# A change to a kernel

A Trainium2 kernel in raw Bass. Each change is traced through the code before it is run; then its result is given, and at the end why.

## The inputs

From the reference program:

~~~python
kernel_name = 'mk_gnn_preln_d1_gnn_r8_f1d2cb'
_drawn_inputs = setup_inputs
def setup_inputs(seed: int=0):
    np.random.seed(seed)
    _w = jnp.asarray
    def _rec_inputs():
        import jax
        import jax.numpy as jnp
        _gk = jax.random.key(seed)
        x = -0.000202 + 1 * jax.random.normal(jax.random.fold_in(_gk, 1), (6250, 128), jnp.float32)
        src = jax.random.randint(jax.random.fold_in(_gk, 2), (100000,), 0, 6250, jnp.int32)
        dst = jax.random.randint(jax.random.fold_in(_gk, 3), (100000,), 0, 6250, jnp.int32)
        _o = jnp.argsort(dst, stable=True)
        src = src[_o]
        dst = dst[_o]
        edge_attr_128 = -8.16379e-05 + 0.999858 * jax.random.normal(jax.random.fold_in(_gk, 12), (100000, 128), jnp.float32)
        return (x, src, dst, edge_attr_128)
    x, src, dst, edge_attr_128 = _rec_inputs()
    def _L0_gnn_setup():
        import jax, jax.numpy as jnp
        import numpy as np
        N_NODES = 6250
        N_EDGES = 100000
        NODE_DIM = 128
        EDGE_DIM = 128
        OUT_FEATS = 128
        key = jax.random.key(seed)
        k1, k2, k3, k4, k5, k6 = jax.random.split(key, 6)
        node_features = jax.random.normal(k1, (N_NODES, NODE_DIM), dtype=jnp.float32)
        edge_features = jax.random.normal(k2, (N_EDGES, EDGE_DIM), dtype=jnp.float32)
        src = jax.random.randint(k3, (N_EDGES,), 0, N_NODES, dtype=jnp.int32)
        dst = jax.random.randint(k4, (N_EDGES,), 0, N_NODES, dtype=jnp.int32)
        in_dim = 2 * NODE_DIM + EDGE_DIM
        W = jax.random.normal(k5, (OUT_FEATS, in_dim), dtype=jnp.float32) / np.sqrt(in_dim)
        b = jax.random.normal(k6, (OUT_FEATS,), dtype=jnp.float32) * 0.01
        return {'node_features': node_features, 'edge_features': edge_features, 'src': src, 'dst': dst, 'W': W, 'b': b}
    _L0_gnn_all = _L0_gnn_setup()
    _L0_gnn_in = {k: v for k, v in _L0_gnn_all.items() if k in ('W', 'b')}
    del _L0_gnn_all
    return {'x': x, 'src': src, 'dst': dst, 'edge_attr_128': edge_attr_128, 'L0_gnn_W': _L0_gnn_in['W'], 'L0_gnn_b': _L0_gnn_in['b']}
def setup_inputs(seed=0):
    import zlib
    import numpy as np
    out = dict(_drawn_inputs(seed))
    spreads = {}
    factors = {'L0_gnn_b': 25.993}
    for name, (base, spread) in spreads.items():
        noise = np.random.default_rng([zlib.crc32(name.encode()), seed]).standard_normal(out[name].shape)
        drawn = base * np.exp(spread * noise) if base else spread * noise
        out[name] = jnp.asarray(drawn.astype(out[name].dtype))
    for name, factor in factors.items():
        out[name] = (out[name] * factor).astype(out[name].dtype)
    return out
~~~

## The kernel

This version passes the check below. Parts that the changes do not touch are left out, as marked.

~~~python
from contextlib import ExitStack
import concourse.bass as bass
import concourse.mybir as mybir
FP32, BF16, FP16, I32 = mybir.dt.float32, mybir.dt.bfloat16, mybir.dt.float16, mybir.dt.int32
ALU = mybir.AluOpType
ACT = mybir.ActivationFunctionType
AX = mybir.AxisListType
ds = bass.ds
P = 128
N, E, F = 6250, 100000, 128
EPS = 1e-5
NT = -(-N // P)
NLAST = N - (NT - 1) * P
CHUNKS = [(0, 8), (8, 16), (16, 24), (24, 32), (32, 40), (40, 46), (46, NT)]
# ... lines 15 to 18 left out
J = 5
SUB = P * J
ROW = 2 * SUB
TPR = ROW // P
ROWS = E // ROW
# ... lines 24 to 27 left out
SPS = 6
STEPS = E // SUB // SPS
SUBS = STEPS * SPS
COUNTED = tuple(3 - i % 2 for i in range(STEPS))
ORDER = {3: (0, 3, 1, 4, 2, 5), 2: (2, 0, 3, 1, 4, 5)}
CT = max(COUNTED) * J
TILES = [k * J for k in COUNTED]
# ... lines 35 to 41 stand in the diff
WMID, CMID = (WIN - 1) / 2, (CW - 1) / 2
HI = 50
HALF = HI // 2 * CW
PARTS = 3
NC = {15: 140, 10: 98}
SLACK = 15
# ... lines 48 to 50 left out
assert all((CLEARED_AT + 1) * (CW - 1) < v for v in CLEAR.values())
NPACK = 8
SUB_MID, SUB_SLACK = 200, 55
ESLOTS = 5
GSLOTS = 5
# ... lines 56 to 63 stand in the diff
APPLY = [min(max(NT * PARTS * (k - APPLY_FROM) // (APPLY_TO - APPLY_FROM), 0), NT * PARTS) for k in range(SPS * J + 1)]
COUNTS = [[min(n * k // COUNTS_TO, n) for k in range(SPS * J + 1)] for n in TILES]
GW = 448
GWINS = -(-N // GW)
GP, GJ = 125, 5
GSTEPS = E // (GP * GJ)
GPARTS = [(v, min(v + 5, GWINS)) for v in range(0, GWINS, 5)]
assert 5 * GSTEPS * GJ * 16 < 2 ** 16
# ... lines 72 to 82 stand in the diff
    with ctx:
        def sb(name, shape, dt):
            return ctx.enter_context(nc.sbuf_tensor(name, shape, dt))
        def sem(name):
            return ctx.enter_context(nc.semaphore(name))
        h_dram = nc.dram_tensor("h_table", [N, PARTS * F], BF16, kind="Internal").ap()
# ... lines 89 to 95 stand in the diff
        gathered = sb("gathered", [P, GSLOTS, J, PARTS * F], BF16)
        gather_idx = sb("gather_idx", [P, GATHERS, J], I32)
        hot = sb("hot", [P, HOTS, J, WIN], FP32)
        hot_code = sb("hot_code", [P, CHOTS, 2 * HALF], BF16)
        hot_lo = sb("hot_lo", [P, CHOTS, P], BF16)
        rel_t = sb("rel_t", [P, ROWS * TPR], FP32)
        code_t = sb("code_t", [P, ROWS * TPR], FP32)
        lo_t = sb("lo_t", [P, ROWS * TPR], FP32)
# ... lines 104 to 110 stand in the diff
        w_in = sb("w_in", [P, 3 * F], FP32)
        wt = sb("wt", [P, 3, F], FP32)
        b_all = sb("b_all", [P, F], FP32)
        eps = sb("eps", [P, 1], FP32)
        stats = sb("stats", [P, NT, 6], FP32)
# ... lines 116 to 127 left out
        tail_edges = stats[0:TP, :, :].rearrange("p t k -> p (t k)")[:, 0:TJ * F]
        tail_rows = w_in[0:TP, :].bitcast(BF16).rearrange("p (j f) -> p j f", j=TJ)
        lent = counts_flat[:, :].bitcast(FP32)
        rel_sub = lent[0:ROWS, 0:ROW]
        iota_i = lent[:, ROW:ROW + 2 * HALF].bitcast(I32)
# ... lines 133 to 139 stand in the diff
        mv = early[:, 0:2 * NT].rearrange("p (t k) -> p t k", k=2)
        std, rstd, shift = (early[:, k * NT:(k + 1) * NT] for k in (2, 3, 4))
        dst_f, src_f = (edge_rows[0:ROWS, 2 * k:2 * k + 2, :].rearrange("p b n -> p (b n)") for k in range(2))
        dst_i, src_i, lo_i = (v.bitcast(I32) for v in (dst_f, src_f, lo_f))
        count_ps = ctx.enter_context(nc.psum_tensor("count_ps", [P, 4, 512], FP32))
        win_ps = ctx.enter_context(nc.psum_tensor("win_ps", [P, 2, 512], FP32))
        apply_ps = ctx.enter_context(nc.psum_tensor("apply_ps", [P, 512], FP32))
        turn_ps = ctx.enter_context(nc.psum_tensor("turn_ps", [P, 512], FP32))
# ... lines 148 to 152 left out
        x_in = [sem(f"x_in{c}") for c in range(NCH)]
        w_ld, ids_in, small_in = sem("w_ld"), sem("ids_in"), sem("small_in")
        zero_tail, consts = sem("zero_tail"), sem("consts")
        iota_done, eye = sem("iota_done"), sem("eye")
        mv_ready, std_ready, scale_ready, h_ready = (sem(n) for n in ("mv_ready", "std_ready", "scale_ready", "h_ready"))
# ... lines 158 to 165 stand in the diff
        ids_ready, ids_t, ids_copied = sem("ids_ready"), sem("ids_t"), sem("ids_copied")
        wt_ps, wt_ready = sem("wt_ps"), sem("wt_ready")
        flag_ps, flag_ready = sem("flag_ps"), sem("flag_ready")
        acc_zero = sem("acc_zero")
        edges_in = [sem(f"edges_in{k}") for k in range(ESLOTS)]
        idx_in = [sem(f"idx_in{k}") for k in range(2)]
        rows_in = [sem(f"rows_in{k}") for k in range(GSLOTS)]
        falls_ready, offs_ready = sem("falls_ready"), sem("offs_ready")
        hot_ready, subs_done = sem("hot_ready"), sem("subs_done")
        chot_ready, counted, cleared, copied, joined = (sem(n) for n in ("chot_ready", "counted", "cleared", "copied", "joined"))
        applied, subs_added, apply_added = sem("applied"), sem("subs_added"), sem("apply_added")
        gathers_begun = sem("gathers_begun")
        tail_in, tail_gathered, tail_hot_ready = sem("tail_in"), sem("tail_gathered"), sem("tail_hot_ready")
        tail_done, sums_ready = sem("tail_done"), sem("sums_ready")
        g_in = [sem(f"g_in{k}") for k in range(len(GPARTS))]
        g_rows = [sem(f"g_rows{k}") for k in range(len(GPARTS))]
# ... lines 182 to 189 stand in the diff
            return v[t0 * P:t1 * P, :].rearrange("(t p) f -> p t f", p=P)
        g_edges = edge_rows[0:GP, 0, :]
        g_gathered = gathered[0:GP, 0, :, :]
        g_idx = gather_idx[0:GP, GATHERS - 2, :]
        g_dst_i = gather_idx[0:GP, GATHERS - 1, :]
        g_dst = stats[0:GP, 0, 0:GJ]
        g_iota_f = lent[:, 0:GW]
        g_hots = lent[0:GP, GW:(1 + GJ) * GW].rearrange("p (j w) -> p j w", j=GJ)
        g_hots_bf = hot_code[0:GP, :, :].rearrange("p c w -> p (c w)")[:, 0:GJ * GW].rearrange("p (j w) -> p j w", j=GJ)
# ... lines 199 to 214 stand in the diff
            i, p = n // SPS, n % SPS
            s = ORDER[COUNTED[i]][p]
            return i * SPS + s, s >= COUNTED[i]
        def gather_of(n):
            i, p = n // SPS, n % SPS
# ... lines 220 to 230 left out
        def _(sp):
            for c in range(NCH):
                t0, t1 = CHUNKS[c]
                if c < NCH - 1:
                    sp.dma_start(h[:, t0:t1, :], x_tiles(x, t0, t1)).then_inc(x_in[c], 16)
                else:
                    sp.dma_start(h[:, t0:NT - 1, :], x_tiles(x, t0, NT - 1)).then_inc(x_in[c], 16)
                    sp.wait_ge(zero_tail, 1)
                    sp.dma_start(h[0:NLAST, NT - 1, :], x[(NT - 1) * P:N, :]).then_inc(x_in[c], 16)
            sp.dma_start(tail_dst[:, :], dst[TAIL0:E].rearrange("(p j) -> p j", j=TJ)).then_inc(small_in, 16)
            sp.dma_start(tail_idx[:, :], src[TAIL0:E].rearrange("(p j) -> p j", j=TJ)).then_inc(small_in, 16)
            sp.dma_start(tail_first[:, :], dst[TAIL0:TAIL0 + 1].rearrange("(a n) -> a n", a=1).to_broadcast([TP, 1])).then_inc(small_in, 16)
# ... lines 243 to 246 left out
            sp.dma_start(next_first[ROWS - 1:ROWS, :], dst[TAIL0:TAIL0 + 1].rearrange("(a n) -> a n", a=1)).then_inc(small_in, 16)
            def load_indices(i):
# ... lines 249 to 251 left out
                sp.dma_start(gather_idx[:, g0:g1, :], ids).then_inc(idx_in[i % 2], 16)
            for i in range(2):
                load_indices(i)
            for c in range(NCH):
                sp.wait_ge(parts_ready, c + 1)
                t0, t1 = CHUNKS[c][0], min(CHUNKS[c][1], NT - 1)
                sp.dma_start(h_dram[t0 * P:t1 * P, :].rearrange("(t p) n -> p t n", p=P),
                             parts[:, t0:t1, :, :].rearrange("p t a f -> p t (a f)")).then_inc(h_stored, 16)
            sp.dma_start(h_dram[(NT - 1) * P:N, :], parts[0:NLAST, NT - 1, :, :].rearrange("p a f -> p (a f)")).then_inc(h_stored, 16)
# ... lines 261 to 272 stand in the diff
                    sp.wait_ge(g_step, n + 1)
                    sp.dma_start(g_edges, edge[ds(e0, GP * GJ), :].rearrange("(p j) f -> p (j f)", j=GJ)).then_inc(g_in, 16)
                    sp.dma_start(g_idx, src[ds(e0, GP * GJ)].rearrange("(p j) -> p j", j=GJ)).then_inc(g_in, 16)
                    sp.dma_start(g_dst_i, dst[ds(e0, GP * GJ)].rearrange("(p j) -> p j", j=GJ)).then_inc(g_in, 16)
                for k, (v0, v1) in enumerate(GPARTS):
# ... lines 278 to 286 stand in the diff
                    if n >= ESLOTS:
                        sp.wait_ge(subs_done, n - ESLOTS + 1)
                    e0 = sub_at(n)[0] * SUB
                    sp.dma_start(edge_rows[:, n % ESLOTS, :], edge[e0:e0 + SUB, :].rearrange("(p j) f -> p (j f)", j=J)
# ... lines 291 to 308 stand in the diff
            pool.wait_ge(eye, 1)
            pool.affine_select(out=ident[:, :], in_=ident[:, :], compare_op=ALU.not_equal, fill=1.0, base=0,
                               pattern=[[-1, P]], channel_multiplier=1).then_inc(eye, 1)
            pool.iota(iota_i, pattern=[[1, 2 * HALF]], base=0, channel_multiplier=0).then_inc(iota_done, 1)
            pool.wait_ge(iota_done, 1)
            pool.tensor_scalar(iota_h[:, :], iota_i, -CMID, None, ALU.add).then_inc(iota_done, 1)
            pool.tensor_scalar(iota_f[:, :], iota_i[:, 0:WIN], -WMID, None, ALU.add).then_inc(iota_done, 1)
            pool.memset(acc[:, 0, :], 0.0).then_inc(acc_zero, 1)
            subs, tiles = (dst_f.rearrange("r (s n) -> r s n", n=n) for n in (SUB, P))
# ... lines 318 to 320 left out
            pool.tensor_scalar(first_sub[:, :], subs[:, :, 0], WMID, None, ALU.add).then_inc(pool_step, 1)
            pool.tensor_scalar(first_tile[:, :], tiles[:, :, 0], CMID, None, ALU.add).then_inc(pool_step, 1)
            pool.wait_ge(pool_step, 3)
            pool.tensor_tensor(rel_sub.rearrange("r (s n) -> r s n", n=SUB), subs,
                               first_sub[:, :].unsqueeze(2).to_broadcast([ROWS, 2, SUB]), ALU.subtract).then_inc(dst_rel, 1)
# ... lines 326 to 331 left out
            pool.tensor_tensor(src_f, src_f, dst_f, ALU.add).then_inc(ids_ready, 1)
# ... lines 333 to 348 left out
            with pool.Else():
                def gather_sub(g):
# ... lines 351 to 355 left out
                    if g >= GSLOTS:
                        pool.wait_ge(subs_done, gather_at[g - GSLOTS] + 1)
                        pool.sem_inc(gathers_begun, 1)
# ... lines 359 to 369 left out
        def _(act):
# ... lines 371 to 373 left out
            act.dma_start(b_all[:, :], b.rearrange("(a n) -> a n", a=1).to_broadcast([P, F])).then_inc(w_ld, 16)
# ... lines 375 to 377 left out
            def root(c):
                act.wait_ge(mv_ready, c + 1)
                tiles = slice(*CHUNKS[c])
                act.activation(std[:, tiles], mv[:, tiles, 1], ACT.Sqrt, bias=eps[:, 0:1]).then_inc(std_ready, 1)
            def second_part(c):
                act.wait_ge(res_ready, c + 1)
# ... lines 384 to 390 stand in the diff
                act.wait_ge(ids_t, n + 1)
                o = (rel_t, code_t, lo_t)[n // 2][:, 0:ROWS * TPR].rearrange("p (r c) -> p c r", c=TPR)[:, (n % 2) * J:(n % 2) * J + J, :]
                act.copy(o, ids_ps(n)[:, 0:J * ROWS].rearrange("p (c r) -> p c r", r=ROWS)).then_inc(ids_copied, 1)
            root(0)
            for c in range(NCH):
# ... lines 396 to 398 left out
                for t in range(*CHUNKS[c]):
                    last = act.activation(h[:, t, :], h[:, t, :], ACT.Relu, bias=shift[:, t:t + 1], scale=rstd[:, t:t + 1])
                last.then_inc(h_ready, 1)
                act.wait_ge(h_ready, c + 1)
                act.copy(parts[:, slice(*CHUNKS[c]), 0, :], h[:, slice(*CHUNKS[c]), :]).then_inc(hi_ready, 1)
# ... lines 404 to 407 left out
                for n in IDS_COPIED_AT.get(c, ()):
                    copy_ids(n)
            second_part(NCH - 1)
# ... lines 411 to 428 stand in the diff
                    return nc.values_load_multi_w_load_instructions(
                        packed[0:1, i, 3:3 + words], engines=[act.engine], min_val=0, max_val=2 ** 24 - 1,
                        skip_runtime_bounds_check_because="each is made of three numbers below 256")[1]
                def clear(i):
                    n = TILES[i]
                    act.activation(counts[:, i % 2, :, CLEAR[n]:NC[n]], eps[:, 0:1].unsqueeze(2).to_broadcast([P, HI, 2 * SLACK]),
                                   ACT.Copy, scale=0.0).then_inc(cleared, 1)
                def copy_counts(i, c, off):
# ... lines 437 to 444 left out
                    lo = 0 if c == 0 else 1
# ... lines 446 to 451 left out
                for i in range(STEPS):
                    words = words_next
                    for c in range(TILES[i]):
                        if c == CLEARED_AT:
                            clear(i)
# ... lines 457 to 464 stand in the diff
            def link(instruction):
                nonlocal steps
                steps += 1
                instruction.then_inc(dve_step, 1)
                dve.wait_ge(dve_step, steps)
            dve.memset(h[:, NT - 1:, :], 0.0).then_inc(zero_tail, 1)
# ... lines 471 to 473 left out
            def moments(c):
                dve.wait_ge(x_in[c], 16 if c < NCH - 1 else 32)
                for t in range(*CHUNKS[c]):
                    last = dve.bn_stats(stats[:, t, :], h[:, t, :])
                link(last)
                for t in range(*CHUNKS[c]):
                    last = dve.bn_aggr(mv[:, t, :], stats[:, t, :])
                last.then_inc(mv_ready, 1)
            def scales(c):
                tiles = slice(*CHUNKS[c])
                dve.wait_ge(std_ready, c + 1)
                link(dve.reciprocal(rstd[:, tiles], std[:, tiles]))
                dve.scalar_tensor_tensor(out=shift[:, tiles], in0=mv[:, tiles, 0], scalar=-1.0, in1=rstd[:, tiles],
                                         op0=ALU.mult, op1=ALU.mult).then_inc(scale_ready, 1)
# ... lines 488 to 496 left out
            def falls_in_rows():
# ... lines 498 to 504 left out
                dve.sem_inc(falls_ready, 1)
            def far_rows():
# ... lines 507 to 511 left out
                dve.scalar_tensor_tensor(out=outside[0:ROWS, 0:1], in0=worst[0:ROWS, 2:3], scalar=1.0 - CW,
                                         in1=worst[0:ROWS, 0:1], op0=ALU.add, op1=ALU.max).then_inc(outside_ready, 1)
            def far_steps():
                tiles = tile_base.rearrange("a (i t) -> a i t", t=SPS * J)
                dve.tensor_copy(packed[:, :, 0], tiles[:, :, 0])
                link(dve.tensor_tensor(offs, tiles, tiles[:, :, 0:1].to_broadcast([1, STEPS, SPS * J]), ALU.subtract))
# ... lines 518 to 523 stand in the diff
                                         op0=ALU.mult, op1=ALU.add)
                dve.scalar_tensor_tensor(out=packed[:, :, 2], in0=offs[:, :, 5 * J], scalar=256.0, in1=offs[:, :, 4 * J],
                                         op0=ALU.mult, op1=ALU.add)
                link(dve.scalar_tensor_tensor(out=part_packed[:, :, 3:8], in0=offs[:, :, 2:17:3], scalar=256.0, in1=offs[:, :, 1:16:3],
                                              op0=ALU.mult, op1=ALU.add))
                dve.scalar_tensor_tensor(out=packed[:, :, 1], in0=offs[:, :, 3 * J], scalar=65536.0, in1=part_packed[:, :, 1],
# ... lines 530 to 535 stand in the diff
                dve.sem_inc(outside_ready, 1)
                dve.sem_inc(offs_ready, 1)
            def far_tail():
                dve.tensor_copy(tail_rel[:, :], tail_dst[:, :])
                link(dve.tensor_copy(tail_first_f[:, :], tail_first[:, :]))
# ... lines 541 to 543 left out
                dve.sem_inc(outside_ready, 1)
            def third_part(c):
                dve.wait_ge(low_ready, c + 1)
                dve.tensor_copy(parts[:, slice(*CHUNKS[c]), 2, :], rest(c)).then_inc(parts_ready, 1)
# ... lines 548 to 560 left out
            link(dve.tensor_scalar(flag_f[:, :], flag_f[:, :], 0.25, None, ALU.is_gt))
            dve.tensor_copy(flag[:, :], flag_f[:, :]).then_inc(flag_ready, 1)
            third_part(NCH - 1)
            dve.wait_ge(flag_ready, 1)
            dve.wait_ge(acc_zero, 1)
# ... lines 566 to 579 stand in the diff
                for k, (v0, v1) in enumerate(GPARTS):
                    with dve.Fori(v0, v1) as v:
                        with dve.Fori(0, GSTEPS) as step:
# ... lines 583 to 587 left out
                            for j in range(GJ):
                                dve.tensor_scalar(g_hots[:, j, :], g_iota_f[0:GP, :], g_dst[:, j:j + 1], None, ALU.is_equal)
                                last = dve.tensor_scalar(g_hots_bf[:, j, :], g_iota_f[0:GP, :], g_dst[:, j:j + 1], None, ALU.is_equal)
                            last.then_inc(g_hot, 1)
                        dve.wait_ge(g_closed, v + 1)
                        dve.tensor_copy(acc[:, :, ds(v * GW, GW)], win_ps[:, :, 0:GW]).then_inc(g_saved, 1)
                        dve.tensor_scalar(g_iota_f, g_iota_f, float(GW), None, ALU.add).then_inc(g_dve, 1)
# ... lines 595 to 600 stand in the diff
                        dve.wait_ge(subs_done, n - HOTS + 1)
                    s = sub_at(n)[0]
                    dve.tensor_tensor(hot[:, n % HOTS, :, :], rel_t[:, s * J:(s + 1) * J].unsqueeze(2).to_broadcast([P, J, WIN]),
                                      iota_f[:, :].unsqueeze(1).to_broadcast([P, J, WIN]), ALU.is_equal).then_inc(hot_ready, 1)
# ... lines 605 to 614 left out
                def add_sub(n, base):
                    dve.wait_ge(subs_done, n + 1)
                    if n >= 1:
                        dve.wait_ge(subs_added, n)
                    m = (n + 1) // SPS - 1
                    if m >= 1:
                        dve.wait_ge(apply_added, m)
                    k = 2 if sub_at(n)[1] else 1
                    o = acc[:, 0:k, ds(base, WIN)]
                    dve.tensor_tensor(o, o, win_ps[:, n % 2, 0:k * WIN].rearrange("p (k w) -> p k w", k=k), ALU.add
                                      ).then_inc(subs_added, 1)
# ... lines 626 to 636 left out
                dve.tensor_tensor(tail_hot[:, :, :], tail_rel[:, :].unsqueeze(2).to_broadcast([TP, TJ, WIN]),
                                  iota_f[0:TP, :].unsqueeze(1).to_broadcast([TP, TJ, WIN]), ALU.is_equal).then_inc(tail_hot_ready, 1)
# ... lines 639 to 648 left out
                for i in range(STEPS):
                    sub_words, tile_words = words_next
                    step_base[i] = sub_words[0]
                    for p in range(SPS):
# ... lines 653 to 655 left out
                        for c in range(COUNTS[i][p * J], COUNTS[i][(p + 1) * J]):
                            if c > 0:
                                join(i, c, tile_words)
                            if TILE0[i] + c + CHOTS < TILE0[STEPS]:
                                count_hot(TILE0[i] + c + CHOTS)
                        if p == LOAD_AT and i + 1 < STEPS:
                            words_next = words_of(i + 1)
                        add_sub(n, nc.s_assert_within(sub_base(sub_words, ORDER[COUNTED[i]][p]), 0, N - 1,
# ... lines 664 to 671 stand in the diff
                dve.wait_ge(apply_added, STEPS)
# ... lines 673 to 693 stand in the diff
            pe.wait_ge(w_ld, 32)
            for k in range(3):
                last = pe.transpose(win_ps[:, 0, k * F:(k + 1) * F], w_in[:, k * F:(k + 1) * F], ident[:, :])
            last.then_inc(wt_ps, 1)
# ... lines 698 to 702 left out
            def residue(c):
                pe.wait_ge(hi_ready, c + 1)
                if c >= 2:
# ... lines 706 to 717 stand in the diff
                    pe.wait_ge(dst_rel, 1)
                    view = rel_sub[:, n * SUB:(n + 1) * SUB].rearrange("r (p j) -> r j p", j=J)
                else:
                    pe.wait_ge(ids_ready, 1)
                    at = (n % 2) * SUB
                    view = (src_f if n < 4 else lo_f)[:, at:at + SUB].rearrange("r (j p) -> r j p", p=P)
# ... lines 724 to 727 left out
                for j in range(J):
                    last = pe.transpose(ids_ps(n)[:, j * ROWS:(j + 1) * ROWS], view[:, j, :], eye_r)
                last.then_inc(ids_t, 1)
            pe.wait_ge(minus_ready, 1)
# ... lines 732 to 739 left out
            for k in range(3):
                last = pe.transpose(turn_ps[0:1, k * P:(k + 1) * P], outside[:, k:k + 1], ident[:, :])
            last.then_inc(flag_ps, 1)
            less_second(NCH - 1)
            pe.wait_ge(wt_ready, 1)
# ... lines 745 to 772 stand in the diff
                    pe.wait_ge(g_in, 48 * (m + 1))
                    pe.wait_ge(g_rows, 16 * GJ * (m + 1))
                    pe.wait_ge(g_hot, n + 1)
                    for j in range(GJ):
                        pe.matmul(win_ps[:, 0, 0:GW], g_edges[:, j * F:(j + 1) * F], g_hots[:, j, :], start=False, stop=False)
                        for m in range(PARTS):
                            last = pe.matmul(win_ps[:, 1, 0:GW], g_gathered[:, j, m * F:(m + 1) * F], g_hots_bf[:, j, :],
                                             start=False, stop=False)
                    last.then_inc(g_step, 1)
                pe.sem_inc(g_saved, 1)
                for part, (v0, v1) in enumerate(GPARTS):
                    with pe.Fori(v0, v1) as v:
# ... lines 785 to 788 left out
                            n = v * GSTEPS + step
                            products(n - v0 * GSTEPS, n, g_in[part], g_rows[part])
# ... lines 791 to 803 stand in the diff
                    if n >= 2:
                        pe.wait_ge(subs_added, n - 1)
                def open_rows(n):
                    g = gather_of(n)
                    pe.wait_ge(rows_in[g % GSLOTS], 16 * J * (g // GSLOTS + 1))
# ... lines 809 to 815 left out
                def count(k):
# ... lines 817 to 822 left out
                    for a in range(2):
                        last = pe.matmul(count_ps[:, 2 * (k % 2) + a, 0:HALF], hot_lo[:, k % CHOTS, :],
                                         hot_code[:, k % CHOTS, a * HALF:(a + 1) * HALF], start=True, stop=True)
                    last.then_inc(counted, 1)
# ... lines 827 to 831 left out
                def apply(i, m0, m1):
                    n = NC[TILES[i]]
                    for m in range(m0, m1):
                        last = pe.matmul(apply_ps[:, 0:n], parts[:, m // PARTS, m % PARTS, :], counts[:, i % 2, m // PARTS, 0:n],
                                         start=m == 0, stop=m == NT * PARTS - 1)
                    if m1 == NT * PARTS and m1 > m0:
                        last.then_inc(applied, 1)
                pe.wait_ge(parts_ready, NCH)
                pe.wait_ge(h_ready, NCH)
                for i in range(STEPS):
                    for p in range(SPS):
                        n = i * SPS + p
                        open_sub(n)
                        for j in range(J):
                            at = p * J + j
# ... lines 847 to 852 left out
                            if not sub_at(n)[1]:
                                last = edge_product(n, j)
                            elif j < 2:
                                for e in range(3 * j, 3 + 2 * j):
                                    last = edge_product(n, e)
                            else:
                                if j == 2:
                                    open_rows(n)
# ... lines 861 to 871 stand in the diff
                pe.wait_ge(tail_in, 16)
                pe.wait_ge(tail_gathered, 16 * TJ)
                for j in range(TJ):
                    pe.matmul(win_ps[:, 0, 0:WIN], tail_edges[:, j * F:(j + 1) * F], tail_hot[:, j, :], start=j == 0, stop=j == TJ - 1)
                for m in range(TJ * PARTS):
                    j, part = m // PARTS, m % PARTS
# ... lines 878 to 893 stand in the diff
    from concourse import bacc
    from concourse.bass_utils import run_bass_kernel_spmd
# ... lines 896 to 904 left out
~~~

## The check

Each version is built for the chip and then run in the instruction-level simulator with its race detector on. The run must end, and the outputs must be finite and agree with the reference within bounds. A version can fail by a data race, a semaphore race, a deadlock, NaN or inf, wrong values, a read of memory that it has not written, or a refusal by the build. The simulator fills memory that was never written with NaN and refuses most reads of bytes that still belong to an earlier tile.

## Change 1, to the kernel above

~~~diff
--- before.py
+++ after.py
@@ -35,7 +35,6 @@
 TILE0 = [sum(TILES[:i]) for i in range(STEPS + 1)]
 GATHER0 = [sum(SPS - k for k in COUNTED[:i]) for i in range(STEPS + 1)]
 GATHERS = GATHER0[STEPS]
-TURNS = 13
 assert SUBS * SUB == TAIL0
 WIN = 64
 CW = 13
@@ -56,8 +55,7 @@
 HOTS = 5
 HOTS_AHEAD = 4
 CHOTS = 5
-TURN = 4
-assert TURN * TURNS >= NT
+EARLY_NODES = 80
 APPLY_FROM, APPLY_TO = 2, (SPS - 1) * J
 COUNTS_TO = SPS * J - 2
 LOAD_AT = 2
@@ -72,11 +70,13 @@
 assert GSTEPS * GP * GJ == E
 ACCW = max(GW * GWINS, N + WIN, N + CB)
 FB = 4
-XHOMES = ((0, 12, "edges", J), (12, 40, "rows", 0), (40, 48, "edges", J + 12), (48, NT, "rows", 28))
-XG = 28 + NT - 48
-X1 = (SUBS - 2, ((0, 12), (12, 34)))
-X2 = (SUBS - 1, ((34, 40), (40, 48), (48, NT)))
-assert NT == 49 and ESLOTS == J == 5 and SUBS % ESLOTS == 1 and GSLOTS == 5 and GATHERS % GSLOTS == 1
+GROUPS = [(t, min(t + FB, NT)) for t in range(0, NT, FB)]
+STEP_NODES = SPS * SUB * N // E
+LAST_STEP = [-(-(t1 * P + EARLY_NODES) // STEP_NODES) - 1 for t0, t1 in GROUPS]
+FINISHED_IN = [i + 2 for i in LAST_STEP if i + 2 < STEPS]
+LATE = len(FINISHED_IN)
+assert len(set(FINISHED_IN)) == LATE and LATE == len(GROUPS) - 2 and SPS * SUB * N % E == 0
+XCH = ((0, 12), (12, 24), (24, 36), (36, NT))
 def gnn_program(nc, x, src, dst, edge, W, b, out):
     nc.disable_value_cache = True
     ctx = ExitStack()
@@ -89,7 +89,8 @@
         h = sb("h", [P, NT, F], FP32)
         acc = sb("acc", [P, 2, ACCW], FP32)
         parts = sb("parts", [P, NT, PARTS, F], BF16)
-        staged = sb("staged", [P, TURN, F], FP32)
+        staged = sb("staged", [P, FB + 1, F], FP32)
+        minus_eye = sb("minus_eye", [P, P], BF16)
         counts_flat = sb("counts", [P, 2 * HI * CB], BF16)
         counts = counts_flat[:, :].rearrange("p (b q n) -> p b q n", b=2, n=CB)
         edge_rows = sb("edge_rows", [P, ESLOTS, J * F], FP32)
@@ -104,7 +105,7 @@
         packed = sb("packed", [1, STEPS, NPACK], I32)
         next_first = sb("next_first", [ROWS, 1], I32)
         gaps = sb("gaps", [ROWS, TPR], FP32)
-        offs_far = sb("offs_far", [1, 2, STEPS], FP32)
+        offs_far = sb("offs_far", [1, 3, STEPS], FP32)
         ident = sb("ident", [P, P], FP32)
         iota_h = sb("iota_h", [P, 2 * HALF], FP16)
         iota_f = sb("iota_f", [P, WIN], FP32)
@@ -133,7 +134,6 @@
         lo_f = lent[0:ROWS, 2 * ROW:3 * ROW]
         falls = lent[0:ROWS, 3 * ROW:4 * ROW]
         tile_base = lent[0:1, 4 * ROW:4 * ROW + TPR * ROWS].bitcast(I32)
-        minus_eye = gathered[:, 0, 0, 0:P]
         offs = gathered[:, 1, :, :].rearrange("p j f -> p (j f)").bitcast(FP32)[0:1, 0:TPR * ROWS].rearrange("a (i t) -> a i t", t=SPS * J)
         part_packed = falls[0:1, 0:STEPS * NPACK].rearrange("a (i k) -> a i k", k=NPACK)
         early = hot[:, :, :, :].rearrange("p s j w -> p (s j w)")
@@ -158,8 +158,8 @@
         hi_ready, res_ready, mid_ready, low_ready, parts_ready = (
             sem(n) for n in ("hi_ready", "res_ready", "mid_ready", "low_ready", "parts_ready"))
         minus_ready = sem("minus_ready")
-        staged_ready, turned, turn_copied = sem("staged_ready"), sem("turned"), sem("turn_copied")
-        own_done, own_ready = sem("own_done"), sem("own_ready")
+        turned, turn_copied = sem("turned"), sem("turn_copied")
+        group_done, group_read, out_ready, stored = (sem(n) for n in ("group_done", "group_read", "out_ready", "stored"))
         h_stored = sem("h_stored")
         dve_step, pool_step, act_step = sem("dve_step"), sem("pool_step"), sem("act_step")
         dst_rel, src_ready, outside_ready = sem("dst_rel"), sem("src_ready"), sem("outside_ready")
@@ -182,8 +182,7 @@
         g_step, g_hot = sem("g_step"), sem("g_hot")
         g_iota, g_open, g_closed, g_saved = sem("g_iota"), sem("g_open"), sem("g_closed"), sem("g_saved")
         g_dve = sem("g_dve")
-        x_back = [sem(f"x_back{c}") for c in range(2)]
-        last_done, last_sum, last_out, out_ready, stored = (sem(n) for n in ("last_done", "last_sum", "last_out", "out_ready", "stored"))
+        x_back = [sem(f"x_back{c}") for c in range(len(XCH))]
         def in_use(r):
             return P if r < NT - 1 else NLAST
         def x_tiles(v, t0, t1):
@@ -199,16 +198,13 @@
         g_iota_i, g_zero = (gathered[:, k, :, :].rearrange("p j f -> p (j f)")[:, 0:2 * GW].bitcast(I32 if k == 1 else FP32)
                             for k in (1, 2))
         g_zero = g_zero[0:1, :]
-        x_edges = edge_rows[:, :, :].rearrange("p k n -> p (k n)").rearrange("p (t f) -> p t f", f=F)
-        x_rows = gathered[:, 1:GSLOTS, :, :].rearrange("p k j f -> p (k j f)").bitcast(FP32)
-        x_rows = x_rows[:, 0:XG * F].rearrange("p (t f) -> p t f", f=F)
-        def x_again(t0, t1):
-            for lo, hi, view, at in XHOMES:
-                if lo <= t0 and t1 <= hi:
-                    return (x_edges if view == "edges" else x_rows)[:, at + t0 - lo:at + t1 - lo, :]
-        groups = [(t, min(t + FB, NT)) for t in range(0, NT, FB)]
-        def turn_tiles(k):
-            return k * TURN, min(NT, (k + 1) * TURN)
+        def turn_bank(g):
+            return turn_ps[:, :] if g < LATE else count_ps[:, g - LATE, :]
+        def sum_bank(g):
+            return turn_ps[:, :] if g < LATE else count_ps[:, g - LATE + 2, :]
+        def staged_tiles(g):
+            at = 0 if g <= LATE else FB
+            return staged[:, at:at + GROUPS[g][1] - GROUPS[g][0], :]
         def top(v):
             return v.bitcast(BF16).rearrange("p (n k) -> p n k", k=2)[:, :, 1]
         def sub_at(n):
@@ -261,12 +257,21 @@
             sp.wait_ge(flag_ready, 1)
             sp.wait_ge(ids_t, 6)
             general = sp.value_load(flag[0:1, 0:1], min_val=0, max_val=1)
-            def x_loads(ranges, done):
-                for t0, t1 in ranges:
-                    if t1 < NT:
-                        sp.dma_start(x_again(t0, t1), x_tiles(x, t0, t1)).then_inc(done, 16)
-                    else:
-                        sp.dma_start(x_again(t0, NT)[0:NLAST, 0, :], x[t0 * P:N, :]).then_inc(done, 16)
+            def load_x(c):
+                t0, t1 = XCH[c]
+                if t1 < NT:
+                    sp.dma_start(h[:, t0:t1, :], x_tiles(x, t0, t1)).then_inc(x_back[c], 16)
+                else:
+                    sp.dma_start(h[:, t0:NT - 1, :], x_tiles(x, t0, NT - 1)).then_inc(x_back[c], 16)
+                    sp.dma_start(h[0:NLAST, NT - 1, :], x[(NT - 1) * P:N, :]).then_inc(x_back[c], 16)
+            def store(g):
+                t0, t1 = GROUPS[g]
+                sp.wait_ge(out_ready, g + 1)
+                if t1 < NT:
+                    sp.dma_start(x_tiles(out, t0, t1), h[:, t0:t1, :]).then_inc(stored, 16)
+                else:
+                    assert t1 - t0 == 1
+                    sp.dma_start(out[t0 * P:N, :], h[0:NLAST, t0, :]).then_inc(stored, 16)
             with sp.If(general):
                 def load(step, n, g_in):
                     e0 = sp.snap(step * (GP * GJ))
@@ -278,9 +283,10 @@
                     with sp.Fori(v0, v1) as v:
                         with sp.Fori(0, GSTEPS) as step:
                             load(step, v * GSTEPS + step, g_in[k])
-                sp.wait_ge(sums_ready, 1)
-                x_loads(X1[1], x_back[0])
-                x_loads(X2[1], x_back[1])
+                for c in range(len(XCH)):
+                    load_x(c)
+                for g in range(len(GROUPS)):
+                    store(g)
             with sp.Else():
                 sp.dma_start(tail_edges[:, :], edge[TAIL0:E, :].rearrange("(p j) f -> p (j f)", j=TJ)).then_inc(tail_in, 16)
                 for n in range(SUBS):
@@ -291,18 +297,18 @@
                                  ).then_inc(edges_in[n % ESLOTS], 16)
                     if n % SPS == 0 and 2 <= n // SPS + 1 < STEPS:
                         load_indices(n // SPS + 1)
-                sp.wait_ge(subs_done, X1[0])
-                x_loads(X1[1], x_back[0])
-                sp.wait_ge(subs_done, X2[0])
-                x_loads(X2[1], x_back[1])
-            for g, (t0, t1) in enumerate(groups):
-                sp.wait_ge(out_ready, g + 1)
-                if t1 < NT:
-                    sp.dma_start(x_tiles(out, t0, t1), h[:, t0:t1, :]).then_inc(stored, 16)
-                else:
-                    assert t1 - t0 == 1
-                    sp.dma_start(out[t0 * P:N, :], h[0:NLAST, t0, :]).then_inc(stored, 16)
-            sp.wait_ge(stored, 16 * len(groups))
+                    if n % SPS == 3:
+                        i = n // SPS
+                        if 1 <= i <= len(XCH):
+                            load_x(i - 1)
+                        if i - 2 in FINISHED_IN:
+                            store(FINISHED_IN.index(i - 2))
+                for g, f in enumerate(FINISHED_IN):
+                    if f + 2 >= STEPS:
+                        store(g)
+                for g in range(LATE, len(GROUPS)):
+                    store(g)
+            sp.wait_ge(stored, 16 * len(GROUPS))
         @block.gpsimd
         def _(pool):
             pool.memset(ident[:, :], 0.0).then_inc(eye, 1)
@@ -384,7 +390,7 @@
                 act.copy(parts[:, slice(*CHUNKS[c]), 1, :], rest(c)).then_inc(mid_ready, 1)
             def copy_wt():
                 act.wait_ge(eye, 2)
-                act.activation(minus_eye, ident[:, :], ACT.Copy, scale=-1.0).then_inc(minus_ready, 1)
+                act.activation(minus_eye[:, :], ident[:, :], ACT.Copy, scale=-1.0).then_inc(minus_ready, 1)
                 act.wait_ge(wt_ps, 1)
                 act.copy(wt[:, :, :], win_ps[:, 0, 0:3 * F].rearrange("p (k f) -> p k f", k=3)).then_inc(wt_ready, 1)
             def copy_ids(n):
@@ -411,18 +417,14 @@
             act.wait_ge(parts_ready, NCH)
             act.wait_ge(flag_ready, 1)
             general = act.value_load(flag[0:1, 0:1], min_val=0, max_val=1)
-            def stage(i):
-                act.wait_ge(own_done, i + 1)
-                t0, t1 = turn_tiles(i)
-                act.copy(staged[:, 0:t1 - t0, :], h[:, t0:t1, :]).then_inc(staged_ready, 1)
-            def copy_turned(i):
-                act.wait_ge(turned, i + 1)
-                t0, t1 = turn_tiles(i)
-                act.copy(staged[:, 0:t1 - t0, :], turn_ps[:, 0:(t1 - t0) * F].rearrange("p (t f) -> p t f", f=F)).then_inc(turn_copied, 1)
+            def copy_turned(g):
+                act.wait_ge(turned, g + 1)
+                w = (GROUPS[g][1] - GROUPS[g][0]) * F
+                act.activation(staged_tiles(g), turn_bank(g)[:, 0:w].rearrange("p (t f) -> p t f", f=F), ACT.Copy, scale=-1.0
+                               ).then_inc(turn_copied, 1)
             with act.If(general):
-                for i in range(TURNS):
-                    stage(i)
-                    copy_turned(i)
+                for g in range(len(GROUPS)):
+                    copy_turned(g)
             with act.Else():
                 def offsets(i):
                     words = (TILES[i] + 1) // 3
@@ -457,8 +459,10 @@
                         if c == CLEARED_AT + 2 and i + 1 < STEPS:
                             words_next = offsets(i + 1)
                         copy_counts(i, c, words)
-                        if c == TILES[i] // 2 and i % 2 == 0:
-                            copy_turned(i // 2)
+                        if c == TILES[i] // 2 and i in FINISHED_IN:
+                            copy_turned(FINISHED_IN.index(i))
+                for g in range(LATE, len(GROUPS)):
+                    copy_turned(g)
         @block.vector
         def _(dve):
             steps = 0
@@ -518,6 +522,8 @@
                 for k, n in enumerate(TILES):
                     if k < 2:
                         dve.tensor_scalar(offs_far[:, 0, k::2], offs[:, k::2, n - 1], float(NC[n] - CW - SLACK), None, ALU.subtract)
+                dve.scalar_tensor_tensor(out=offs_far[:, 2, :], in0=iota_i[0:1, 0:STEPS], scalar=float(STEP_NODES), in1=packed[:, :, 0],
+                                         op0=ALU.mult, op1=ALU.subtract)
                 dve.tensor_scalar(offs_far[:, 1, :], offs[:, :, (SPS - 1) * J], float(SUB_MID), SLACK / SUB_SLACK,
                                   ALU.subtract, ALU.mult)
                 dve.scalar_tensor_tensor(out=part_packed[:, :, 1], in0=offs[:, :, 2 * J], scalar=256.0, in1=offs[:, :, J],
@@ -530,6 +536,7 @@
                                          op0=ALU.mult, op1=ALU.add)
                 dve.scalar_tensor_tensor(out=packed[:, :, 3:8], in0=offs[:, :, 3:18:3], scalar=65536.0, in1=part_packed[:, :, 3:8],
                                          op0=ALU.mult, op1=ALU.add)
+                link(dve.tensor_scalar(offs_far[:, 2, :], offs_far[:, 2, :], SLACK / EARLY_NODES, 0.0, ALU.mult, ALU.max))
                 link(dve.tensor_reduce(worst[0:1, 0:1], offs_far[:, :, :].rearrange("a k i -> a (k i)"), AX.X, ALU.max,
                                        apply_absolute_value=True))
                 link(dve.tensor_scalar(outside[0:1, 2:3], worst[0:1, 0:1], float(SLACK), None, ALU.subtract))
@@ -566,14 +573,19 @@
             dve.wait_ge(iota_done, 3)
             dve.wait_ge(ids_copied, 6)
             general = dve.value_load(flag[0:1, 0:1], min_val=0, max_val=1)
-            def own_term(i):
-                dve.wait_ge(own_done, i + 2)
-                t0, t1 = turn_tiles(i)
-                dve.tensor_tensor(h[:, t0:t1, :], turn_ps[:, 0:(t1 - t0) * F].rearrange("p (t f) -> p t f", f=F),
-                                  b_all[:, :].unsqueeze(1).to_broadcast([P, t1 - t0, F]), ALU.add).then_inc(own_ready, 1)
+            def finish(g):
+                t0, t1 = GROUPS[g]
+                rows = in_use(t1 - 1)
+                s = acc[0:rows, 0, t0 * P:t1 * P].rearrange("p (t f) -> p t f", f=F)
+                dve.wait_ge(group_done, g + 1)
+                dve.tensor_tensor(s, sum_bank(g)[0:rows, 0:(t1 - t0) * F].rearrange("p (t f) -> p t f", f=F),
+                                  b_all[0:rows, :].unsqueeze(1).to_broadcast([rows, t1 - t0, F]), ALU.add).then_inc(group_read, 1)
+                dve.wait_ge(group_read, g + 1)
+                c = max(c for c in range(len(XCH)) if XCH[c][0] <= t0)
+                dve.wait_ge(x_back[c], 32 if XCH[c][1] == NT else 16)
+                hg = h[0:rows, t0:t1, :]
+                dve.scalar_tensor_tensor(out=hg, in0=s, scalar=0.0, in1=hg, op0=ALU.max, op1=ALU.add).then_inc(out_ready, 1)
             with dve.If(general):
-                for i in range(TURNS):
-                    own_term(i)
                 dve.wait_ge(g_iota, 2)
                 dve.tensor_copy(g_iota_f, g_iota_i).then_inc(g_dve, 1)
                 dve.wait_ge(g_dve, 1)
@@ -595,6 +607,8 @@
                         dve.wait_ge(g_dve, (v + 1) * (GSTEPS + 1) + 1)
                 dve.wait_ge(g_saved, GWINS + 1)
                 dve.sem_inc(sums_ready, 1)
+                for g in range(len(GROUPS)):
+                    finish(g)
             with dve.Else():
                 def sub_hot(n):
                     if n >= HOTS:
@@ -664,8 +678,10 @@
                                                       skip_runtime_bounds_check_because="it is an edge's dst"))
                         if n + HOTS_AHEAD < SUBS:
                             sub_hot(n + HOTS_AHEAD)
-                    if i % 2 == 1:
-                        own_term(i // 2)
+                        if p == 1 and i - 1 in FINISHED_IN:
+                            finish(FINISHED_IN.index(i - 1))
+                if STEPS - 1 in FINISHED_IN:
+                    finish(LATE - 1)
                 add_apply(STEPS - 1, step_base[STEPS - 1], SUBS)
                 base = dve.value_load(tail_first[0:1, 0:1], min_val=0, max_val=N - 1)
                 dve.wait_ge(tail_done, 1)
@@ -673,21 +689,8 @@
                 o = acc[:, :, ds(base, WIN)]
                 dve.tensor_tensor(o, o, win_ps[:, 0, 0:2 * WIN].rearrange("p (k w) -> p k w", k=2), ALU.add
                                   ).then_inc(sums_ready, 1)
-            dve.wait_ge(own_ready, TURNS + 1)
-            for g, (t0, t1) in enumerate(groups):
-                w = (t1 - t0) * F
-                rows = in_use(t1 - 1)
-                if g == 0:
-                    dve.wait_ge(x_back[0], 32)
-                if t1 > X2[1][0][0]:
-                    dve.wait_ge(x_back[1], 48)
-                dve.wait_ge(last_done, g + 1)
-                hg = h[0:rows, t0:t1, :]
-                dve.tensor_tensor(hg, hg, count_ps[0:rows, g % 4, 0:w].rearrange("p (t f) -> p t f", f=F), ALU.add
-                                  ).then_inc(last_sum, 1)
-                dve.wait_ge(last_sum, g + 1)
-                dve.scalar_tensor_tensor(out=hg, in0=hg, scalar=0.0, in1=x_again(t0, t1)[0:rows, :, :],
-                                         op0=ALU.max, op1=ALU.add).then_inc(out_ready, 1)
+                for g in range(LATE, len(GROUPS)):
+                    finish(g)
         @block.tensor
         def _(pe):
             pe.wait_ge(eye, 2)
@@ -706,12 +709,12 @@
                     pe.wait_ge(parts_ready, c - 1)
                 for tiles, o in rest_views(c):
                     pe.matmul(o, ident[:, :], h[:, tiles, :], start=True, stop=False)
-                    last = pe.matmul(o, minus_eye, parts[:, tiles, 0, :], start=False, stop=True)
+                    last = pe.matmul(o, minus_eye[:, :], parts[:, tiles, 0, :], start=False, stop=True)
                 last.then_inc(res_ready, 1)
             def less_second(c):
                 pe.wait_ge(mid_ready, c + 1)
                 for tiles, o in rest_views(c):
-                    last = pe.matmul(o, minus_eye, parts[:, tiles, 1, :], start=False, stop=True, skip_group_check=True)
+                    last = pe.matmul(o, minus_eye[:, :], parts[:, tiles, 1, :], start=False, stop=True, skip_group_check=True)
                 last.then_inc(low_ready, 1)
             def turn_ids(n):
                 if n < 2:
@@ -745,28 +748,31 @@
             pe.wait_ge(ids_copied, 6)
             pe.wait_ge(wt_ready, 1)
             pe.wait_ge(ids_copied, 6)
-            def turn(i):
-                pe.wait_ge(staged_ready, i + 1)
-                pe.wait_ge(own_ready, i + 1)
-                t0, t1 = turn_tiles(i)
+            def turn(g):
+                t0, t1 = GROUPS[g]
+                if g < LATE:
+                    pe.wait_ge(group_read, g)
                 for k in range(t1 - t0):
-                    last = pe.transpose(turn_ps[:, k * P:(k + 1) * P], staged[:, k, :], ident[:, :])
+                    for m in range(PARTS):
+                        last = pe.matmul(turn_bank(g)[:, k * P:(k + 1) * P], parts[:, t0 + k, m, :], minus_eye[:, :],
+                                         start=m == 0, stop=m == PARTS - 1)
                 last.then_inc(turned, 1)
-            def own_product(i):
-                pe.wait_ge(turn_copied, i + 1)
-                t0, t1 = turn_tiles(i)
-                for k in range(t1 - t0):
-                    last = pe.matmul(turn_ps[:, k * P:(k + 1) * P], staged[:, k, :], wt[:, 0, :], start=True, stop=True)
-                last.then_inc(own_done, 1)
+            def finish_tile(g, k):
+                t0, t1 = GROUPS[g]
+                if k == 0:
+                    pe.wait_ge(turn_copied, g + 1)
+                if k < t1 - t0:
+                    t, rows = t0 + k, in_use(t0 + k)
+                    o = sum_bank(g)[0:rows, k * F:(k + 1) * F]
+                    pe.matmul(o, staged_tiles(g)[:, k, 0:rows], wt[:, 0, :], start=True, stop=False)
+                    pe.matmul(o, acc[:, 0, t * P:t * P + rows], wt[:, 2, :], start=False, stop=False)
+                    last = pe.matmul(o, acc[:, 1, t * P:t * P + rows], wt[:, 1, :], start=False, stop=True)
+                    if k == t1 - t0 - 1:
+                        last.then_inc(group_done, 1)
             pe.wait_ge(flag_ready, 1)
             general = pe.value_load(flag[0:1, 0:1], min_val=0, max_val=1)
-            pe.sem_inc(own_done, 1)
-            pe.sem_inc(own_ready, 1)
             with pe.If(general):
                 pe.wait_ge(parts_ready, NCH)
-                for i in range(TURNS):
-                    turn(i)
-                    own_product(i)
                 pe.wait_ge(g_iota, 2)
                 pe.sem_inc(g_step, 1)
                 def products(m, n, g_in, g_rows):
@@ -791,13 +797,12 @@
                         for k in range(2):
                             last = pe.matmul(win_ps[:, k, 0:GW], g_zero[:, 0:P], g_zero[:, :], start=False, stop=True)
                         last.then_inc(g_closed, 1)
+                pe.wait_ge(sums_ready, 1)
+                for g in range(len(GROUPS)):
+                    turn(g)
+                    for t in range(FB):
+                        finish_tile(g, t)
             with pe.Else():
-                def turn_rows(k):
-                    pe.wait_ge(own_ready, k + 1)
-                    t0, t1 = turn_tiles(k)
-                    for m in range(t1 - t0):
-                        last = pe.transpose(turn_ps[:, m * P:(m + 1) * P], h[:, t0 + m, :], ident[:, :])
-                    last.then_inc(turned, 1)
                 def open_sub(n):
                     pe.wait_ge(edges_in[n % ESLOTS], 16 * (n // ESLOTS + 1))
                     pe.wait_ge(hot_ready, n + 1)
@@ -861,11 +866,17 @@
                                 for m in range((j - 2) * J, (j - 1) * J):
                                     last = row_product(n, m // PARTS, m % PARTS)
                         last.then_inc(subs_done, 1)
-                        if p == 1 and i % 2 == 0:
-                            turn_rows(i // 2)
-                        if p == 1 and i % 2 == 1:
-                            own_product(i // 2)
+                        if i in FINISHED_IN:
+                            g = FINISHED_IN.index(i)
+                            if p == 0:
+                                pe.wait_ge(apply_added, LAST_STEP[g] + 1)
+                                pe.wait_ge(subs_added, SPS * (LAST_STEP[g] + 1))
+                                turn(g)
+                            if p >= SPS - FB:
+                                finish_tile(g, p - (SPS - FB))
                 open_apply(STEPS - 1)
+                for g in range(LATE, len(GROUPS)):
+                    turn(g)
                 apply(STEPS - 1, 0, NT * PARTS)
                 pe.wait_ge(subs_added, SUBS - 1)
                 pe.wait_ge(tail_hot_ready, 1)
@@ -878,16 +889,10 @@
                     last = pe.matmul(win_ps[:, 0, WIN:2 * WIN], tail_rows[:, j, part * F:(part + 1) * F], top(tail_hot[:, j, :]),
                                      start=m == 0, stop=m == TJ * PARTS - 1)
                 last.then_inc(tail_done, 1)
-            pe.wait_ge(sums_ready, 1)
-            for g, (t0, t1) in enumerate(groups):
-                if g >= 4:
-                    pe.wait_ge(last_sum, g - 3)
-                for t in range(t0, t1):
-                    rows = in_use(t)
-                    o = count_ps[0:rows, g % 4, (t - t0) * F:(t - t0 + 1) * F]
-                    pe.matmul(o, acc[:, 0, t * P:t * P + rows], wt[:, 2, :], start=True, stop=False)
-                    last = pe.matmul(o, acc[:, 1, t * P:t * P + rows], wt[:, 1, :], start=False, stop=True)
-                last.then_inc(last_done, 1)
+                pe.wait_ge(sums_ready, 1)
+                for g in range(LATE, len(GROUPS)):
+                    for t in range(FB):
+                        finish_tile(g, t)
 _INS = ["x", "src", "dst", "edge_attr_128", "L0_gnn_W", "L0_gnn_b"]
 def kernel(**inputs):
     import numpy as np
~~~

### Trace

1. Hunks in order.
   - Constants: TURNS and TURN go. EARLY_NODES, GROUPS, STEP_NODES, LAST_STEP, FINISHED_IN, LATE and XCH arrive.
   - Buffers: `staged` grows from 4 to FB + 1 tiles, `minus_eye` gets its own BF16 tensor, and `offs_far` gets a third row.
   - Semaphores: the own_* and last_* sets go. `group_done`, `group_read` and four `x_back` arrive.
   - Helpers: `turn_bank` and `sum_bank` choose between `turn_ps` and the `count_ps` banks, `staged_tiles` the tiles of `staged`.
   - SP: `load_x` writes x back into `h`, and `store` is interleaved with the edge loads.
   - ACT: `copy_turned` scales by -1 and runs in the steps of FINISHED_IN.
   - DVE: a new far-step test, and `finish(g)` in place of `own_term` and the closing loop.
   - PE: `turn` is made of matmuls against `minus_eye`. `finish_tile` runs inside the step loop.

2. Constants. STEPS = 100000//640//6 = 26. STEP_NODES = 3840*6250/100000 = 240, remainder 0.
   - NT = 49 gives 13 groups, the last one (48, 49).
   - LAST_STEP is ceil((512(g+1)+80)/240)-1 for g = 0 to 11: 2, 4, 6, 8, 10, 13, 15, 17, 19, 21, 23, 25. For g = 12 it is ceil(6352/240)-1 = 26.
   - FINISHED_IN is [4, 6, 8, 10, 12, 15, 17, 19, 21, 23, 25], so LATE = 11 = 13-2, and the assertion holds.

3. Is `h` free when `load_x` overwrites it? SP stored every chunk of `parts` after `sp.wait_ge(parts_ready, c + 1)`. Each `parts_ready` follows `low_ready`, which follows the PE reads of `h` in `residue`. The new `turn` reads `parts`, not `h`. ACT's hi copy of `h` precedes `hi_ready`, which the residue waits on. Closed by the chain ending at `parts_ready`.

4. Are the new matmuls legal and right? `parts` and `minus_eye` are both BF16. The three parts accumulate in one 128-column group with `start=m == 0`, and each group ends before the next begins. The Trainium skill says that a first matmul clears the bits of the bank and not the data, so finished columns survive. The result is minus the transpose, and ACT's `scale=-1.0` undoes the sign. `finish_tile` pairs `staged` (FP32) with `wt` (FP32). The fault looked for is not there.

5. Can `acc` still change under `finish_tile`? `turn(g)` waits `apply_added` for LAST_STEP + 1 and `subs_added` for 6*(LAST_STEP + 1). Later steps write from their own base upwards. The new row 2 of `offs_far` holds max(0, (240i - base_i)*15/80), and the flag, raised above 0.25, limits it to 15.25, so base_i is at least 240i - 81. For g = 0, step 3 starts at 639 or more, above 512. Closed for g = 0 by the row's scaling line.

6. The far-step operand `iota_i[0:1, 0:STEPS]` is written by the Pool iota. The DVE wait ahead of `far_steps` is in lines left out. Pool waits `iota_done` itself before the later `dst_rel` increment, so an indirect order is plausible. This remains a minor uncertainty.

7. Does SP block the edge stream? At n = 6i+3 with i-2 in FINISHED_IN it waits `out_ready`. For g = 0 that is step 6, while `finish(0)` is issued by DVE in step 5, p = 1. SP is already past `subs_done` n-4, so the edges for step 5 are issued. x chunks load in steps 1 to 4, before the first `finish` in step 5. f = 25 is the only group stored after the loop before the late ones. No cycle here.

8. PE inside step f, against ACT inside step f. PE runs `turn(g)` after p = 0, then `finish_tile(g, p - (SPS - FB))` from p = 2. With k = 0 that executes `pe.wait_ge(turn_copied, g + 1)`. So PE stands there after sub-step p = 2, having passed at = 0 to 14.
   ACT increments `turn_copied` in `copy_turned`, placed after `copy_counts(i, c, words)` under `if c == TILES[i] // 2 and i in FINISHED_IN`. ACT must therefore first copy counts 0 to TILES//2 of that step. Has PE issued that many before p = 3?

9. PE's counting lines 847 to 852 are left out. The printed schedule is `COUNTS = [[min(n * k // COUNTS_TO, n) ...` with COUNTS_TO = 28. The DVE side takes `range(COUNTS[i][p * J], COUNTS[i][(p + 1) * J])` within the same step i, and prepares hots for tile c + CHOTS. The 31 entries fit at and at + 1 for 30 products, so PE has issued COUNTS[i][15] tiles by the end of p = 2.
   - Even step, i = 4: COUNTED = 3, so n = 15. COUNTS[15] = 225//28 = 8, tiles 0 to 7. ACT needs c = 15//2 = 7. That is exactly enough, so ACT gets through and PE resumes.
   - Odd step, i = 15: COUNTED = 3 - 1 = 2, so n = 10. COUNTS[15] = 150//28 = 5, tiles 0 to 4. ACT needs c = 10//2 = 5, the sixth tile. COUNTS reaches 6 only at k = 17, which is at = 16, in p = 3.

10. Follow i = 15, g = 5. PE waits for `turn_copied` 6 after p = 2 and cannot issue tile 5's `count`. ACT copies tiles 0 to 4, enters `copy_counts(15, 5, ...)`, and needs the `counted` increment of tile 5, made by `last.then_inc(counted, 1)` in PE's `count`. ACT's queue is strict FIFO, so the later `copy_turned` cannot pass. DVE can make the hot for tile 5 early, but cannot increment `counted` or `turn_copied`. PE waits on ACT and ACT waits on PE.
   The earlier code called `copy_turned` only in even steps and took the product in the following odd step, so odd steps never met this. Steps 17 to 25 have the same numbers.

11. Could PE count one tile ahead in the missing lines? The printed COUNTS starts at 0, DVE joins by the same table, and the hots are prepared by `TILE0[i] + c + CHOTS`. No printed line gives PE a lead. The wait inside `copy_counts` is also in missing lines, but a copy of tile c out of `count_ps` needs tile c counted.

12. Late groups. `turn(11)` and `turn(12)` use `count_ps` banks 0 and 1, with sums in banks 2 and 3, after `open_apply(STEPS - 1)`. Its wait is not printed, but the last apply must follow the last counts. `staged` tiles 0 to 3 are reused by g = 11 after PE's in-order products of g = 10, and g = 12 uses tile 4. No earlier fault.

13. General branch: `sums_ready` precedes `turn`, `group_read` orders the bank's reuse, and ACT has no interleaved counts. That branch closes, but ordinary sorted inputs take the other one.

14. Weighing. The only fault found is the cycle in step 15 between `pe.wait_ge(turn_copied, g + 1)` and ACT's copy of count 5. It is fixed by engine order and does not depend on timing. The reservation is the unprinted PE counting lines. The forecast is a hang.

Verdict before the run: it deadlocks (chance of passing: 24 in 100).

### Result

The version deadlocked.

~~~text
DeadlockException: Deadlock detected!
simulate(): machine quiescent with 17 timeline(s) still parked — deadlock:
  Core 0: PE waits for ACT, ACT waits for PE.
  The program has branches, so an instruction said to be still to come may never run.
  Core 0: PE is stuck at I-23514 (Matmult, kernel.py:767): turn_copied (Sem125) is 5 and must be >= 6. ACT I-4974 (Activation, kernel.py:423) would add 1, but comes 5 instructions after I-4961, where ACT is stuck; 7 more instructions would add to it.
  Core 0: ACT is stuck at I-4961 (EventSemaphore, just after kernel.py:449): counted (Sem162) is 195 and must be >= 196. PE I-23531 (Matmult, kernel.py:829) would add 1, but comes 13 instructions after I-23514, where PE is stuck; 129 more instructions would add to it.
  Core 0: DVE is stuck at I-13565 (RegisterAlu, just after kernel.py:617): copied (Sem164) is 195 and must be >= 196. ACT I-4962 (TensorCopy, kernel.py:449) would add 1, but comes 4 instructions after I-4961, where ACT is stuck; 129 more instructions would add to it.
  Core 0: PL is stuck at I-1796 (EventSemaphore, just before kernel.py:366): subs_done (Sem160) is 93 and must be >= 95. PE I-23566 (Matmult, kernel.py:815) would add 1, but comes 46 instructions after I-23514, where PE is stuck; 62 more instructions would add to it.
  Core 0: SP is stuck at I-467 (DMACopy, kernel.py:296): sub
~~~

## Trying a fix

Step 10 found this. PE's line has turn_copied 5 of 6; ACT's has counted 195 of 196, with TILE0[15] = 190 and five tiles counted. A repair on ACT's side must put `copy_turned` behind tile 4 at latest in odd steps; moving ACT's call leaves PE's order alone. SP's line is cut.

~~~diff
--- before.py
+++ after.py
@@ -460,5 +460,5 @@
                             words_next = offsets(i + 1)
                         copy_counts(i, c, words)
-                        if c == TILES[i] // 2 and i in FINISHED_IN:
+                        if c == TILES[i] // 2 - 1 and i in FINISHED_IN:
                             copy_turned(FINISHED_IN.index(i))
                 for g in range(LATE, len(GROUPS)):
~~~

`copy_turned` now follows tile 4 in odd steps and tile 6 in even ones. By the end of p = 2 PE has counted 5 and 8 tiles, so both are in reach. `turn(g)` follows p = 0, where COUNTS[5] is 1 or 2, so ACT's wait on `turned` closes no new cycle. No buffer or count grows. The remaining risk is a race or a wait first reached after step 15, in the late groups or the unprinted `open_apply`; it looks smaller than the chance of passing. Chance of passing: 82 in 100.

The patched version passed the check.

The run confirms the cure: ACT's signal now needs 5 counted tiles in odd steps and 7 in even ones, against the 5 and 8 that PE has issued. It adds no wait and gives up no part of the change. Odd steps have no tile to spare, so PE may still stand at `finish_tile` until tile 4 is copied. A later `finish_tile` in PE's step would be another place to mend. The patched version was not run on a chip.

## Why change 1 failed

A signal given inside a shared loop must not need an item that its waiter issues only after the wait. The code's waits decide this; the Trainium skill adds that ScalarE's queue is strict FIFO, so ACT cannot pass its blocked copy. Before the change, `own_product` waited one step after `copy_turned`, when the tile counts had moved on. A chip would hang too (not run).

The trace in hindsight. The forecast was right, by the real cause. Steps 8 to 10 decided it, with the 8 tiles issued against 8 needed of the even step, the 5 against 6 of step 15, and the place of g = 5.

Steps 9 and 11 rested on the left-out PE counting lines; the message settles that PE had no lead. The 5 and 8 of the try rest on the same lines: the message gives the 5, and `turn_copied` at 5 shows that the five even steps got past the copy of tile 7, which needs 8 counted. Step 10 took the `counted` wait in `copy_counts` from left-out lines, and the message confirms it. The indirect order guessed in step 6 and the unprinted wait of step 12 raised no failure in the patched version, which is a simulator result only.

To carry over. When a handshake between two engines is moved inside a loop that they already share through another counter, count for each loop length how many items the first engine has issued before its new wait, and compare that with how many the second engine needs before its new signal; do it for the odd steps as well as the even ones.
